# A change to a kernel

A Trainium2 kernel in raw Bass. Each change is traced through the code before it is run; then its result is given, and at the end why.

## The inputs

From the reference program:

~~~python
kernel_name = 'mk_seq_postln_d1_jaxref_r4_5f6fe2'
~~~

The reference program's inputs, by name, type and shape:

~~~text
L0_attn_x: float32 [2, 2048, 256]
L0_attn_Wq: float32 [256, 1024]
L0_attn_Wk: float32 [256, 1024]
L0_attn_Wv: float32 [256, 1024]
L0_attn_Wproj: float32 [1024, 256]
L0_attn_q_rms_w: float32 [64]
L0_attn_k_rms_w: float32 [64]
L0_attn_omega: float32 [16]
L0_attn_u: float32 [16, 64]
L0_ffn_w1_w: float32 [1024, 256]
L0_ffn_w1_s: float32 [1024]
L0_ffn_w2_w: float32 [1024, 256]
L0_ffn_w2_s: float32 [1024]
L0_ffn_h1_w: float32 [1024, 1024]
L0_ffn_h1_s: float32 [1024]
L0_ffn_h2_w: float32 [1024, 1024]
L0_ffn_h2_s: float32 [1024]
L0_ffn_w3_w: float32 [256, 1024]
L0_ffn_w3_s: float32 [256]
~~~

## The kernel

This version passes the check below. Parts that the changes do not touch are left out, as marked.

~~~python
import concourse.bass as bass
from concourse import mybir
from contextlib import ExitStack
F32 = mybir.dt.float32
F32R = mybir.dt.float32r
ACT = mybir.ActivationFunctionType
ALU = mybir.AluOpType
AX = mybir.AxisListType
B, T, C = 2, 2048, 256
H, D = 16, 64
HID = 1024
P = 128
TT = T // P
KC = C // P
QB = 512
NQB = T // QB
TQ = QB // P
NEG = -1.0e30
EPS_RMS, EPS_U, EPS_LN = 1e-5, 1e-6, 1e-5
CQ, CK, CG, CV = 0, D, 2 * D, 2 * D + 1
WCOLS = 3 * D + 2
ONE = WCOLS - 1
R_BIAS, R_SHIFT = D, 96
UNITS = [(qb, kt) for qb in range(NQB) for kt in range(TQ * (qb + 1))]
MAXES = [(qt, kc) for qt in range(TT) for kc in range(qt // TQ + 1)]
NU, NM = len(UNITS), len(MAXES)
LAG = 2
LEAD = 5
PR = 4
NPJ = TT // 2
NTR = 2 * NQB + NQB
NYM = 3
NXT = TT // 2
PAIRS = H // 2
OUTS = NQB * NYM
SOFTPLUS_PARTS = 7
GATE_PARTS = SOFTPLUS_PARTS + 2
GATE = 23
IDENT_MADE = 2
GP_CONSTANTS = 20 + H + 2
BEFORE = 2 * NU
def group_end(qb):
    return sum(1 for qt, _ in MAXES if qt // TQ <= qb)
def segment_steps(main, turned, projected, more, odd, new_x):
    extra = []
    if turned:
# ... lines 47 to 49 left out
        for v, (qt, kc) in enumerate(MAXES):
            qb = qt // TQ
            at = max(0.10 + 0.84 * v / (NM - 1), 0.01 + 0.045 * (2 * qb + 1) + 0.02)
            extra.append((at, ("max", v)))
# ... lines 54 to 63 left out
    if more:
        extra += [(0.60, ("weights",))]
    if main and not odd:
        extra += [(0.12, ("output weights",))]
    extra.sort(key=lambda e: e[0])
    length = [min(TQ, TQ * (qb + 1) - kt) for qb, kt in UNITS]
    steps, done, outs = [], 0, []
    def tile(name, u):
        if u < NU if main else u >= NU:
            steps.append((name, u % NU, not main))
        elif main and turned:
            steps.append((name, u - NU, True))
    if not main:
        steps = [step for _, step in extra]
        if not turned:
            return steps
    for u in range(LEAD if main else NU, NU + LEAD):
        tile("scores", u)
        tile("values", u - LAG)
        qb, kt = UNITS[(u - LAG) % NU]
        if main and u - LAG < NU and kt == TQ * (qb + 1) - 1:
            steps.append(("divide", qb))
            if odd:
                outs += [(u + 1 + i, ("out", qb, i)) for i in range(NYM)]
        done += length[u % NU]
        while outs and outs[0][0] <= u:
            steps.append(outs.pop(0)[1])
        while main and extra and (extra[0][0] * sum(length) <= done or u == NU + LEAD - 1):
            steps.append(extra.pop(0)[1])
    assert not outs
    return steps
def attention(nc, x, wq, wk, wv, wproj, q_rms_w, k_rms_w, omega, u, sum_dram):
    ctx = ExitStack()
    with ctx:
        def sb(name, shape, dt=F32):
            return ctx.enter_context(nc.sbuf_tensor(name, shape, dt))
        def pb(name):
            return ctx.enter_context(nc.psum_tensor(name, [P, 512], F32))
        def sem(name):
            return ctx.enter_context(nc.semaphore(name))
        ident = sb("ident", [P, P])
        ident_r = sb("ident_r", [P, P], F32R)
        mask_kq = sb("mask_kq", [P, P], F32R)
        mask_qk = sb("mask_qk", [P, P], F32R)
# ... lines 108 to 122 left out
        k_ext = [sb(f"k_ext{i}", [P, T], F32R) for i in range(2)]
        q_ext = [sb(f"q_ext{i}", [P, T], F32R) for i in range(2)]
        q_max = [sb(f"q_max{i}", [P, T], F32R) for i in range(2)]
        bias = [sb(f"bias{i}", [P, TT, NQB]) for i in range(2)]
        away = sb("away", [P, TT, NQB])
        key_no = sb("key_no", [P, TT])
        exps = sb("exps", [P, PR, QB])
        y_tok = sb("y_tok", [P, TT, P])
        yt_hi = sb("yt_hi", [P, QB], F32R)
        yt_lo = sb("yt_lo", [P, QB], F32R)
        wp_in = sb("wp_in", [P, C])
        wp_hi = sb("wp_hi", [P, C], F32R)
        wp_lo = sb("wp_lo", [P, C], F32R)
        sumsq = sb("sumsq", [P, 2, TT])
        mean_sq = sb("mean_sq", [P, 2, TT])
        rs = sb("rs", [P, 2, TT])
        power = sb("power", [P, 2 * TT])
        g = sb("g", [P, 10, TT])
        c_hi = sb("c_hi", [P, TT], F32R)
        jc_hi = sb("jc_hi", [P, TT], F32R)
        maxes = sb("maxes", [P, TT, NQB])
        neg_max = sb("neg_max", [P, TT], F32R)
        recip = sb("recip", [P, TQ])
        omega_eff = sb("omega_eff", [P, H])
        slopes = sb("slopes", [P, H])
        u_gate = sb("u_gate", [P, H, D])
        u_norm = sb("u_norm", [P, 2, H])
        half = sb("half", [P, H])
        one = sb("one", [P, KC])
        qk_w = sb("qk_w", [P, D])
        rms_in = sb("rms_in", [P, 2, D])
        ps_s = [pb(f"ps_s{i}") for i in range(2)]
        ps_m = [pb(f"ps_m{i}") for i in range(2)]
        ps_v = pb("ps_v")
        ps_p = pb("ps_p")
        ps_t = pb("ps_t")
        ps_y = pb("ps_y")
        s_par = sem("s_par")
        s_cg = sem("s_cg")
        s_cv = sem("s_cv")
        s_ce = sem("s_ce")
        s_pw = sem("s_pw")
        s_const = sem("s_const")
# ... lines 166 to 171 left out
        wg_done = sem("wg_done")
        w_done = sem("w_done")
        wp_load = sem("wp_load")
        wp_done = sem("wp_done")
        pj_full = sem("pj_full")
        pj_free = sem("pj_free")
        sq_done = sem("sq_done")
        ss_part = sem("ss_part")
        ms_done = sem("ms_done")
        rs_done = sem("rs_done")
        nrm = sem("nrm")
        gate = sem("gate")
        gate_e = sem("gate_e")
        tok_done = sem("tok_done")
        tr_full = sem("tr_full")
        tr_free = sem("tr_free")
        qk_hi = sem("qk_hi")
        dup = [[sem(f"dup{i}{qb}") for qb in range(NQB)] for i in range(2)]
        mx_full = sem("mx_full")
        mx_free = sem("mx_free")
        nm_done = sem("nm_done")
        st_full = sem("st_full")
        ex_done = sem("ex_done")
        pv_done = sem("pv_done")
        rc_done = sem("rc_done")
        y_done = sem("y_done")
        ym_full = sem("ym_full")
        ym_free = sem("ym_free")
        yt_done = sem("yt_done")
        sum_out = sem("sum_out")
        def first_bank(j):
            return (ps_y, ps_v)[j % 2]
        class Segment:
            def __init__(self, main, turned, projected, h_projected, w, h_w, slot, pair=-1, hp=0, ym=0, yt=0, ym_last=0, new_x=False, batch=0):
                self.main, self.turned, self.projected, self.h_projected = main, turned, projected, h_projected
                self.w, self.h_w, self.slot, self.other = w, h_w, slot, 1 - slot
                self.pair, self.hp, self.ym, self.yt, self.ym_last, self.new_x = pair, hp, ym, yt, ym_last, new_x
                self.batch = batch
                self.steps = segment_steps(main is not None, turned is not None, projected is not None,
                                           w is not None, slot == 1, new_x)
            def attended(self, ahead):
                return (self.turned, self.other, self.pair + self.slot) if ahead else (self.main, self.slot, self.pair)
        def over_heads(eng, begin, segment, end):
            begin()
            segment(Segment(None, None, 0, 0, 1, 1, 1))
            segment(Segment(None, 0, 1, 1, 2, 2, 1))
            def pair_of(first, hp, batch):
                g = 2 * (first + hp)
                ym = NXT * (batch + 1) + OUTS * (first + hp)
                yt = NXT * (batch + 1) + NQB * (first + hp)
                h = 2 * hp
                segment(Segment(g, g + 1, g + 2, h + 2, g + 3, h + 3, 0, first + hp, hp, ym, yt, ym, batch=batch))
                return g, h, ym, yt
            for batch in range(B):
# ... lines 226 to 231 left out
                more = batch + 1 < B
                segment(Segment(g + 1, g + 2, g + 3, h + 3, g + 4 if more else None, 0, 1, first + hp, hp, ym, yt, ym, batch=batch))
                hp = PAIRS - 1
                g, ym, yt = g + 2, ym + OUTS, yt + NQB
                if more:
                    segment(Segment(g, g + 1, g + 2, 0, g + 3, 1, 0, first + hp, hp, ym + NXT, yt + NXT, ym, new_x=True, batch=batch))
                    segment(Segment(g + 1, g + 2, g + 3, 1, g + 4, 2, 1, first + hp, hp, ym + NXT, yt + NXT, ym, batch=batch))
                else:
                    segment(Segment(g, g + 1, None, 0, None, 0, 0, first + hp, hp, ym, yt, ym, batch=batch))
                    segment(Segment(g + 1, None, None, 0, None, 0, 1, first + hp, hp, ym, yt, ym, batch=batch))
                end(batch)
        block = ctx.enter_context(nc.Block())
        @block.sync
        def _(sp):
# ... lines 246 to 248 left out
            def load_weights(n, h):
                sp.wait_ge(w_done, 1 + 2 * n)
                for dst, src in ((CQ, wq), (CK, wk), (CV, wv)):
                    sp.dma_start(w_in[:, :, dst:dst + D],
                                 src[:, bass.ds(h * D, D)].rearrange("(k p) d -> p k d", p=P)).then_inc(w_load, 16)
            def load_x_rows(batch, ym, j):
                if j >= 2:
                    sp.wait_ge(ym_full, 1 + ym + j - 1)
                row = batch * T + 2 * j * P
                sp.dma_start(x_rows[j % 2][:], x[row:row + 2 * P, :].rearrange("(t p) c -> p t c", p=P)).then_inc(xr_in[j % 2], 16)
            def load_acc(batch):
                sp.dma_start(acc[:], x[batch * T:(batch + 1) * T, :].rearrange("(t p) c -> p t c", p=P)).then_inc(x_in, 16)
            def begin():
                load_weights(0, 0)
                for j in range(NXT):
                    load_x_rows(0, 0, j)
                load_acc(0)
            def segment(sg):
                if sg.main is not None and sg.slot == 0:
                    sp.wait_ge(wp_done, 1 + 2 * sg.pair)
                    sp.dma_start(wp_in[:], wproj[bass.ds(sg.hp * P, P), :]).then_inc(wp_load, 16)
                if sg.new_x:
                    for j in range(NXT):
                        load_x_rows(1, sg.ym - NXT, j)
                for qc in range(NQB):
                    if sg.turned is not None:
                        n, s = sg.turned, sg.other
                        cols = slice(qc * QB, (qc + 1) * QB)
                        sp.wait_ge(qk_hi, 1 + 2 * NQB * n + 2 * qc + 1)
                        sp.dma_start(k_split[s][0:D, cols].bitcast(F32), k_ext[s][0:D, cols].bitcast(F32)).then_inc(dup[s][qc], 16)
                        sp.wait_ge(qk_hi, 1 + 2 * NQB * n + 2 * qc + 2)
                        sp.dma_start(q_twice[s][0:D, cols].bitcast(F32), q_max[s][0:D, cols].bitcast(F32)).then_inc(dup[s][qc], 16)
                        sp.dma_start(q_twice[s][D:P, cols].bitcast(F32), q_max[s][0:D, cols].bitcast(F32)).then_inc(dup[s][qc], 16)
                if sg.w is not None:
                    load_weights(sg.w, sg.h_w)
            def end(batch):
                for qb in range(NQB):
                    sp.wait_ge(ym_free, 1 + NXT * B + OUTS * PAIRS * (batch + 1) - NYM * (NQB - 1 - qb))
                    sp.dma_start(sum_dram[batch * T + qb * QB:batch * T + (qb + 1) * QB, :].rearrange("(t p) c -> p t c", p=P),
                                 acc[:, qb * TQ:(qb + 1) * TQ, :]).then_inc(sum_out, 16)
                sp.wait_ge(sum_out, 16 * NQB * (batch + 1))
                if batch + 1 < B:
                    load_acc(batch + 1)
            over_heads(sp, begin, segment, end)
        @block.gpsimd
        def _(gp):
            made = [0]
            def link(ins):
                made[0] += 1
                ins.then_inc(s_cg, 1)
                gp.wait_ge(s_cg, made[0])
            gp.sem_inc(w_done, 1)
            gp.sem_inc(wp_done, 1)
            link(nc.gpsimd.memset(ident[:], 0.0))
            link(nc.gpsimd.affine_select(out=ident[:], in_=ident[:], compare_op=ALU.not_equal, fill=1.0, base=0,
                                        pattern=[[-1, P]], channel_multiplier=1))
            assert made[0] == IDENT_MADE
# ... lines 306 to 320 left out
            link(nc.gpsimd.affine_select(out=mask_f[:, 1, :], in_=mask_f[:, 1, :], compare_op=ALU.is_ge, fill=NEG,
                                        base=0, pattern=[[-1, P]], channel_multiplier=1))
            link(nc.gpsimd.memset(k_tok[:, :, R_SHIFT:R_SHIFT + 1], 1.0))
            for r in range(2):
                link(nc.gpsimd.iota(q_tok[:, :, R_BIAS + r:R_BIAS + r + 1], pattern=[[-P, TT], [0, 1]], base=0,
                                   channel_multiplier=-1, allow_small_or_imprecise_dtypes=True))
            link(nc.gpsimd.memset(q_tok[:, :, R_BIAS + 2:R_BIAS + 4], 1.0))
            link(nc.gpsimd.iota(key_no[:], pattern=[[P, TT]], base=0, channel_multiplier=1,
                               allow_small_or_imprecise_dtypes=True))
            link(nc.gpsimd.iota(away[:], pattern=[[P, TT], [-QB, NQB]], base=0, channel_multiplier=1,
                               allow_small_or_imprecise_dtypes=True))
            ytok_rows = y_tok[:].rearrange("p t c -> p (t c)")
            link(nc.gpsimd.iota(ytok_rows[D:D + 2, :], pattern=[[0, NQB], [-1, QB]], base=0, channel_multiplier=0,
                               allow_small_or_imprecise_dtypes=True))
            assert made[0] == GP_CONSTANTS
            gp.wait_ge(s_cv, 2)
            nc.gpsimd.tensor_tensor(u_norm[:, 1, :], u_norm[:, 0, :], half[:], ALU.pow).then_inc(s_pw, 1)
            def split_weights(n):
                gp.wait_ge(w_load, 48 * (n + 1))
                gp.wait_ge(wg_done, n + 2)
                gp.wait_ge(pj_full, 1 + NPJ * n)
                nc.gpsimd.tensor_tensor(w_hi[:], w_in[:], one[:].unsqueeze(2).broadcast_to([P, KC, WCOLS]), ALU.mult).then_inc(w_done, 1)
                gp.wait_ge(w_done, 1 + 2 * n + 1)
                nc.gpsimd.tensor_tensor(w_lo[:], w_in[:], w_hi[:].bitcast(F32), ALU.subtract).then_inc(w_done, 1)
            def begin():
                split_weights(0)
            def segment(sg):
                for step in sg.steps:
                    if step[0] == "weights":
                        split_weights(sg.w)
                    if step[0] == "values in":
                        n = sg.turned
                        gp.wait_ge(pj_free, 1 + NPJ * (n + 1))
                        gp.wait_ge(pv_done, BEFORE + NU * (n - 1))
                        nc.gpsimd.tensor_tensor(values[sg.other][:, :, 0:D], raw[:, :, CV:CV + D],
                                                one[:, 0:1].unsqueeze(2).broadcast_to([P, TT, D]), ALU.mult).then_inc(v_in, 1)
                    if step[0] == "square":
                        n = sg.projected
                        gp.wait_ge(pj_free, 1 + NPJ * (n + 1))
                        if sg.turned is not None:
                            gp.wait_ge(tr_free, 1 + NTR * sg.turned + 2 * NQB)
                        nc.gpsimd.tensor_tensor(k_tok[:, :, 0:D], raw[:, :, CK:CK + D], raw[:, :, CK:CK + D], ALU.mult)
                        nc.gpsimd.tensor_tensor(q_tok[:, :, 0:D], raw[:, :, CQ:CQ + D], raw[:, :, CQ:CQ + D], ALU.mult).then_inc(sq_done, 1)
# ... lines 364 to 369 left out
                    if step[0] == "output weights":
                        gp.wait_ge(wp_load, 16 * (sg.pair + 1))
                        gp.wait_ge(ym_full, 1 + sg.ym_last)
                        nc.gpsimd.tensor_tensor(wp_hi[:], wp_in[:], one[:, 0:1].broadcast_to([P, C]), ALU.mult).then_inc(wp_done, 1)
                        gp.wait_ge(wp_done, 1 + 2 * sg.pair + 1)
                        nc.gpsimd.tensor_tensor(wp_lo[:], wp_in[:], wp_hi[:].bitcast(F32), ALU.subtract).then_inc(wp_done, 1)
            over_heads(gp, begin, segment, lambda batch: None)
        @block.scalar
        def _(act):
# ... lines 379 to 383 left out
            def turn_x(j, ym, bank=ps_y):
                act.wait_ge(ym_full, 1 + ym + j + 1)
                nc.scalar.activation(xt_hi[:, :, j * 2 * P:(j + 1) * 2 * P],
                                     bank[:].rearrange("p (k t) -> p k t", k=KC), ACT.Copy).then_inc(yt_done, 1)
            def begin():
                for j in range(NXT):
                    turn_x(j, 0, first_bank(j))
                act.wait_ge(s_cv, 4)
                nc.scalar.activation(g[:, 1, :], g[:, 0, :], ACT.Exp).then_inc(s_ce, 1)
            def segment(sg):
                for step in sg.steps:
                    if step[0] == "scores":
                        u_ = step[1]
                        n, slot, _ = sg.attended(step[2])
                        qb, kt = UNITS[u_]
                        off = max(0, kt - TQ * qb) * P
                        act.wait_ge(st_full, NU * n + u_ + 1)
                        act.wait_ge(pv_done, BEFORE + NU * n + u_ + 1 - PR)
                        nc.scalar.activation(exps[:, u_ % PR, off:QB], ps_s[u_ % 2][:, off:QB], ACT.Exp,
                                             bias=bias[slot][:, kt, qb:qb + 1]).then_inc(ex_done, 1)
                    if step[0] == "new x":
# ... lines 405 to 417 left out
                    if step[0] == "turn":
                        m, i = sg.turned, step[1]
                        cols = slice((i // 2) * QB, (i // 2 + 1) * QB)
                        dst = (k_ext, q_max)[i % 2][sg.other]
                        act.wait_ge(tr_full, 1 + NTR * m + i + 1)
                        nc.scalar.activation(dst[:, cols], ps_t[:], ACT.Copy).then_inc(qk_hi, 1)
                    if step[0] == "out" and step[2] == 0:
                        qb = step[1]
                        act.wait_ge(ym_full, 1 + sg.ym + NYM * qb + 1)
                        nc.scalar.activation(yt_hi[:], ps_y[:], ACT.Copy).then_inc(yt_done, 1)
            over_heads(act, begin, segment, lambda batch: None)
        @block.vector
        def _(dve):
            def softplus(link, x_ap, out_ap, part):
                e, s, z, p, r = (g[:, i, :] for i in (1, 2, 3, 4, 5))
                if part == 0:
                    link(nc.vector.tensor_scalar(s, e, 2.0, None, ALU.add))
                    link(nc.vector.reciprocal(r, s))
                if part == 1:
                    link(nc.vector.tensor_tensor(s, e, r, ALU.mult))
                    link(nc.vector.tensor_tensor(z, s, s, ALU.mult))
                if part == 2:
                    link(nc.vector.tensor_scalar(p, z, 1.0 / 15, None, ALU.mult))
                for k in {2: (13,), 3: (11, 9), 4: (7, 5), 5: (3,)}.get(part, ()):
                    link(nc.vector.scalar_tensor_tensor(p, p, 1.0 / k, z, ALU.add, ALU.mult))
                if part == 5:
                    link(nc.vector.scalar_tensor_tensor(p, p, 1.0, s, ALU.add, ALU.mult))
                if part == 6:
                    link(nc.vector.tensor_scalar(r, x_ap, 0.0, None, ALU.max))
                    link(nc.vector.scalar_tensor_tensor(out_ap, p, 2.0, r, ALU.mult, ALU.add))
            def turn_x(j, yt, bank=ps_y):
                dve.wait_ge(yt_done, yt + j + 1)
                cols = slice(j * 2 * P, (j + 1) * 2 * P)
                nc.vector.tensor_tensor(xt_lo[:, :, cols], bank[:].rearrange("p (k t) -> p k t", k=KC),
                                        xt_hi[:, :, cols].bitcast(F32), ALU.subtract).then_inc(ym_free, 1)
# ... lines 453 to 456 left out
            def link(ins):
                count[0] += 1
                ins.then_inc(s_cv, 1)
                dve.wait_ge(s_cv, count[0])
# ... lines 461 to 463 left out
            link(nc.vector.tensor_reduce(u_norm[:, 0, :], exps[:, 0:2, :].rearrange("p a (h d) -> p (a h) d", d=D), AX.X, ALU.add))
            link(nc.vector.tensor_scalar(g[:, 6, :], omega_eff[:], 0.0, None, ALU.add))
            link(nc.vector.scalar_tensor_tensor(g[:, 0, :], g[:, 6, :], -1.0, g[:, 6, :], ALU.mult, ALU.min))
            dve.wait_ge(s_ce, 1)
# ... lines 468 to 470 left out
            dve.wait_ge(s_pw, 1)
            link(nc.vector.tensor_scalar(u_norm[:, 0, :], u_norm[:, 1, :], EPS_U, None, ALU.max))
            link(nc.vector.reciprocal(u_norm[:, 1, :], u_norm[:, 0, :]))
            link(nc.vector.tensor_tensor(u_gate[:], u_gate[:], u_norm[:, 1, :].unsqueeze(2).broadcast_to([P, H, D]), ALU.mult))
            link(nc.vector.tensor_scalar(rms_in[:, 1, :], rms_in[:, 1, :], D ** -0.5, None, ALU.mult))
            link(nc.vector.tensor_tensor(u_gate[:], u_gate[:], rms_in[:, 1:2, :].broadcast_to([P, H, D]), ALU.mult))
            link(nc.vector.tensor_tensor(qk_w[:], rms_in[:, 0, :], rms_in[:, 1, :], ALU.mult))
            nc.vector.tensor_copy(ident_r[:], ident[:])
            nc.vector.tensor_copy(mask_kq[:], mask_f[:, 0, :])
            nc.vector.tensor_copy(mask_qk[:], mask_f[:, 1, :])
            rows = y_tok[:].rearrange("p t c -> p (t c)")
            for i in range(2):
                link(nc.vector.tensor_copy(q_ext[i][D:P, :], q_tok[D:P, :, R_BIAS + 4:R_BIAS + 5].broadcast_to([D, TT, P])))
                link(nc.vector.tensor_copy(q_ext[i][D:D + 2, :], rows[D:D + 2, :]))
            nc.vector.memset(mean_sq[:], 1.0).then_inc(s_const, 1)
            dve.sem_inc(wg_done, 1)
            dve.sem_inc(ms_done, 1)
            dve.sem_inc(gate, 1)
            dve.sem_inc(tr_free, 1)
            dve.sem_inc(mx_free, 2)
            dve.sem_inc(nm_done, 1)
            dve.sem_inc(y_done, 1)
            dve.sem_inc(nrm, 1)
            dve.wait_ge(s_const, 1)
            def gate_weights(n, h):
                dve.wait_ge(w_load, 48 * (n + 1))
                dve.wait_ge(wg_done, n + 1)
                nc.vector.tensor_tensor(wg_tmp[:], w_in[:, :, CK:CK + D],
                                        u_gate[:, bass.ds(h, 1), :].broadcast_to([P, KC, D]), ALU.mult).then_inc(wg_t, 1)
                dve.wait_ge(wg_t, n + 1)
                nc.vector.tensor_reduce(w_in[:, :, CG:CG + 1], wg_tmp[:], AX.X, ALU.add).then_inc(wg_done, 1)
            def begin():
                gate_weights(0, 0)
            def segment(sg):
                n, second = sg.main, sg.slot
                m, s = sg.turned, sg.other
                gcount = [0]
                def glink(ins):
                    gcount[0] += 1
                    ins.then_inc(gate, 1)
                    dve.wait_ge(gate, 1 + GATE * sg.projected + gcount[0])
                for step in sg.steps:
                    if step[0] == "weights":
# ... lines 514 to 516 left out
                    if step[0] == "bias":
                        dve.wait_ge(gate, 1 + GATE * (m + 1))
                        dve.wait_ge(ex_done, BEFORE + NU * (m - 1))
                        nc.vector.tensor_tensor(bias[s][:], away[:], k_tok[:, :, R_BIAS:R_BIAS + 1].broadcast_to([P, TT, NQB]),
                                                ALU.mult).then_inc(bias_done, 1)
                    if step[0] == "sumsq":
# ... lines 523 to 531 left out
                    if step == ("gate a", 1):
                        glink(nc.vector.tensor_tensor(q_tok[:, :, 0:D], raw[:, :, CQ:CQ + D],
                                                      rs[:, 1, :].unsqueeze(2).broadcast_to([P, TT, D]), ALU.mult))
                    if step == ("gate b", 0):
                        glink(nc.vector.tensor_tensor(k_tok[:, :, 0:D], raw[:, :, CK:CK + D],
                                                      rs[:, 0, :].unsqueeze(2).broadcast_to([P, TT, D]), ALU.mult))
                    if step == ("gate b", 1):
                        glink(nc.vector.tensor_tensor(q_tok[:, :, 0:D], q_tok[:, :, 0:D],
                                                      qk_w[:].unsqueeze(1).broadcast_to([P, TT, D]), ALU.mult))
                    c, jc = k_tok[:, :, R_BIAS], k_tok[:, :, R_BIAS + 2]
                    if step[0] == "gate c" and step[1] < SOFTPLUS_PARTS:
# ... lines 543 to 545 left out
                    if step == ("gate c", SOFTPLUS_PARTS):
                        glink(nc.vector.tensor_scalar(c, g[:, 7, :], omega_eff[:, bass.ds(sg.h_projected, 1)], None, ALU.mult))
                        glink(nc.vector.tensor_tensor(jc, c, key_no[:], ALU.mult))
                    if step == ("gate c", SOFTPLUS_PARTS + 1):
# ... lines 550 to 554 left out
                    if step[0] == "turn":
                        i = step[1]
                        cols = slice((i // 2) * QB, (i // 2 + 1) * QB)
                        dve.wait_ge(qk_hi, 1 + 2 * NQB * m + i + 1)
                        dst, hi = ((k_split[s][D:P, cols], k_ext[s]), (q_ext[s][0:D, cols], q_max[s]))[i % 2]
                        nc.vector.tensor_tensor(dst, ps_t[0:D, :], hi[0:D, cols].bitcast(F32), ALU.subtract).then_inc(tr_free, 1)
                    if step[0] == "max":
                        v = step[1]
                        qt, kc = MAXES[v]
                        width = min(QB, (qt + 1) * P - kc * QB)
                        dve.wait_ge(mx_full, NM * m + v + 1)
                        if v == 0:
                            dve.wait_ge(nm_done, 1 + NQB * m)
                        nc.vector.tensor_reduce(maxes[:, qt, kc:kc + 1], ps_m[v % 2][:, 0:width], AX.X, ALU.max).then_inc(mx_free, 1)
                    if step[0] == "negmax":
                        qb = step[1]
                        dve.wait_ge(mx_free, 2 + NM * m + group_end(qb))
                        nc.vector.tensor_reduce(neg_max[:, qb * TQ:(qb + 1) * TQ], maxes[:, qb * TQ:(qb + 1) * TQ, 0:qb + 1],
                                                AX.X, ALU.max, negate=True).then_inc(nm_done, 1)
                    if step[0] == "shift":
                        qb = step[1]
                        dve.wait_ge(tr_full, 1 + NTR * m + 2 * NQB + qb + 1)
                        nc.vector.tensor_copy(q_ext[s][R_SHIFT:R_SHIFT + 1, qb * QB:(qb + 1) * QB],
                                              ps_t[R_SHIFT:R_SHIFT + 1, :]).then_inc(tr_free, 1)
                    if step[0] == "divide":
                        qb = step[1]
                        pv = ps_v[:, 0:TQ * (D + 1)].rearrange("p (t c) -> p t c", t=TQ)
                        dve.wait_ge(pv_done, BEFORE + NU * n + len([1 for q, _ in UNITS if q <= qb]))
                        dve.wait_ge(y_done, 1 + NQB * n + qb)
                        nc.vector.reciprocal(recip[:], pv[:, :, D]).then_inc(rc_done, 1)
                        dve.wait_ge(rc_done, NQB * n + qb + 1)
                        nc.vector.tensor_tensor(y_tok[:, qb * TQ:(qb + 1) * TQ, second * D:(second + 1) * D],
                                                pv[:, :, 0:D], recip[:].unsqueeze(2).broadcast_to([P, TQ, D]), ALU.mult).then_inc(y_done, 1)
                    if step[0] == "out":
                        qb, i = step[1], step[2]
                        if i == 0:
                            dve.wait_ge(yt_done, sg.yt + qb + 1)
                            nc.vector.tensor_tensor(yt_lo[:], ps_y[:], yt_hi[:].bitcast(F32), ALU.subtract).then_inc(ym_free, 1)
                        else:
                            t0 = qb * TQ + 2 * (i - 1)
                            if qb == 0 and i == 1:
                                dve.wait_ge(x_in, 16 * (sg.batch + 1))
                            dve.wait_ge(ym_full, 1 + sg.ym + NYM * qb + i + 1)
                            nc.vector.tensor_tensor(acc[:, t0:t0 + 2, :], acc[:, t0:t0 + 2, :],
                                                    ps_y[:].rearrange("p (t c) -> p t c", t=2), ALU.add).then_inc(ym_free, 1)
            over_heads(dve, begin, segment, lambda batch: None)
        @block.tensor
        def _(pe):
            pe.wait_ge(s_cg, IDENT_MADE)
            pe.sem_inc(pj_full, 1)
            pe.sem_inc(tr_full, 1)
            pe.sem_inc(ym_full, 1)
            pe.sem_inc(pv_done, BEFORE)
            def turn_x(j, ym, batch):
                pe.wait_ge(xr_in[j % 2], 16 * (NXT // 2 * batch + j // 2 + 1))
                pe.wait_ge(ym_free, 1 + ym + (max(0, j - 1) if batch == 0 else j))
                bank = first_bank(j) if batch == 0 else ps_y
                for k in range(KC):
                    for t in range(2):
                        last = nc.tensor.transpose(bank[:, (2 * k + t) * P:(2 * k + t + 1) * P],
                                                   x_rows[j % 2][:, t, k * P:(k + 1) * P], ident[:])
                last.then_inc(ym_full, 1)
            def begin():
                for j in range(NXT):
                    turn_x(j, 0, 0)
                pe.wait_ge(s_const, 1)
            def split_product(out, pairs):
                terms = [(a, c) for (ah, al), (ch, cl) in pairs for a, c in ((ah, ch), (ah, cl), (al, ch))]
                for i, (a, c) in enumerate(terms):
                    last = nc.tensor.matmul(out, a, c, start=i == 0, stop=i == len(terms) - 1)
                return last
            def segment(sg):
                m, s = sg.turned, sg.other
                for step in sg.steps:
                    if step[0] == "new x":
                        turn_x(step[1], sg.ym - NXT, 1)
                    if step[0] == "scores":
                        u_ = step[1]
                        n, second, pair = sg.attended(step[2])
                        qb, kt = UNITS[u_]
                        diag = kt >= TQ * qb
                        off = max(0, kt - TQ * qb) * P
                        if kt == 0:
                            pe.wait_ge(tr_free, 1 + NTR * n + 2 * NQB + qb + 1)
                            pe.wait_ge(dup[second][qb], 48 * (pair + 1))
                        if u_ == 0:
                            pe.wait_ge(v_in, 1 + n + 1)
                            pe.wait_ge(bias_done, n + 1)
                        pe.wait_ge(ex_done, BEFORE + NU * n + u_ + 1 - 2)
                        out = ps_s[u_ % 2][:, off:QB]
                        q = slice(qb * QB + off, (qb + 1) * QB)
                        k = slice(kt * P, (kt + 1) * P)
                        nc.tensor.matmul(out, k_split[second][:, k], q_twice[second][:, q], start=True, stop=False)
                        last = nc.tensor.matmul(out, k_ext[second][:, k], q_ext[second][:, q], start=False, stop=not diag)
                        if diag:
                            last = nc.tensor.matmul(ps_s[u_ % 2][:, off:off + P], ident_r[:], mask_kq[:], start=False, stop=True)
                        last.then_inc(st_full, 1)
                    if step[0] == "values":
                        u_ = step[1]
                        n, second, _ = sg.attended(step[2])
                        qb, kt = UNITS[u_]
                        pe.wait_ge(ex_done, BEFORE + NU * n + u_ + 1)
                        if kt == 0:
                            pe.wait_ge(y_done, 1 + NQB * n + qb)
                        for t in range(max(0, kt - TQ * qb), TQ):
                            last = nc.tensor.matmul(ps_v[:, t * (D + 1):(t + 1) * (D + 1)],
                                                    exps[:, u_ % PR, t * P:(t + 1) * P],
                                                    values[second][:, kt, :],
                                                    start=(kt == 0 and t == 0), stop=(kt == TQ * qb + t),
                                                    skip_group_check=True)
                        last.then_inc(pv_done, 1)
                    if step[0] == "project":
# ... lines 667 to 679 left out
                    if step[0] == "turn":
                        i = step[1]
                        if i == 0:
                            pe.wait_ge(gate, 1 + GATE * (m + 1))
                        pe.wait_ge(tr_free, 1 + NTR * m + i)
                        src = (k_tok, q_tok)[i % 2]
                        for t in range(TQ):
                            last = nc.tensor.transpose(ps_t[:, t * P:(t + 1) * P], src[:, (i // 2) * TQ + t, :], ident[:])
                        last.then_inc(tr_full, 1)
                    if step[0] == "max":
                        v = step[1]
                        qt, kc = MAXES[v]
                        if kc == 0 and qt % TQ == 0:
                            pe.wait_ge(qk_hi, 1 + 2 * NQB * m + 2 * (qt // TQ) + 2)
                        pe.wait_ge(mx_free, 2 + NM * m + v + 1 - 2)
                        width = min(QB, (qt + 1) * P - kc * QB)
                        diag = kc == qt // TQ
                        last = nc.tensor.matmul(ps_m[v % 2][:, 0:width], q_max[s][:, qt * P:(qt + 1) * P],
                                                k_ext[s][:, kc * QB:kc * QB + width], start=True, stop=not diag)
                        if diag:
                            last = nc.tensor.matmul(ps_m[v % 2][:, width - P:width], ident_r[:], mask_qk[:], start=False, stop=True)
                        last.then_inc(mx_full, 1)
                    if step[0] == "shift":
                        qb = step[1]
                        pe.wait_ge(nm_done, 1 + NQB * m + qb + 1)
                        pe.wait_ge(tr_free, 1 + NTR * m + 2 * NQB + qb)
                        for t in range(TQ):
                            col = neg_max[:, qb * TQ + t:qb * TQ + t + 1]
                            last = nc.tensor.matmul(ps_t[:, t * P:(t + 1) * P], col.broadcast_to([P, P]), ident_r[:],
                                                    start=True, stop=True)
                        last.then_inc(tr_full, 1)
                    if step[0] == "out":
                        qb, i = step[1], step[2]
                        pe.wait_ge(ym_free, 1 + sg.ym + NYM * qb + i)
                        if i == 0:
                            pe.wait_ge(y_done, 1 + NQB * sg.main + qb + 1)
                            for t in range(TQ):
                                last = nc.tensor.transpose(ps_y[:, t * P:(t + 1) * P], y_tok[:, qb * TQ + t, :], ident[:])
                        else:
                            if qb == 0:
                                pe.wait_ge(wp_done, 1 + 2 * (sg.pair + 1))
                            for t in range(2):
                                tok = slice((2 * (i - 1) + t) * P, (2 * (i - 1) + t + 1) * P)
                                last = split_product(ps_y[:, t * C:(t + 1) * C], [((yt_hi[:, tok], yt_lo[:, tok]), (wp_hi[:], wp_lo[:]))])
                        last.then_inc(ym_full, 1)
            over_heads(pe, begin, segment, lambda batch: None)
NTOK = 512
NBLK = B * T // NTOK
OC = HID // P
NT = NTOK // P
STAGES = 4
AR = 4
def split_sum(nc, out, pairs):
    terms = [(a, c) for (ah, al), (ch, cl) in pairs for a, c in ((ah, ch), (ah, cl), (al, ch))]
    for i, (a, c) in enumerate(terms):
        last = nc.tensor.matmul(out, a, c, start=i == 0, stop=i == len(terms) - 1)
    return last
def stage_target(item, half, table):
    hi, lo, row, narrow = table[item]
    if narrow:
        cut = slice((row + 2 * half) * P, (row + 2 * half + 2) * P)
        return [w[:, :, cut].rearrange("p k (o c) -> p o k c", o=2) for w in (hi, lo)]
    return [w[:, 4 * half:4 * half + 4, row * P:(row + 1) * P] for w in (hi, lo)]
def ffn_up(nc, sum_dram, x1_dram, w1_w, w1_s, w2_w, w2_s, h1_w, h1_s, a_dram):
    ctx = ExitStack()
    with ctx:
        def sb(name, shape, dt=F32):
            return ctx.enter_context(nc.sbuf_tensor(name, shape, dt))
        def pb(name):
            return ctx.enter_context(nc.psum_tensor(name, [P, 512], F32))
        def sem(name):
            return ctx.enter_context(nc.semaphore(name))
        ident = sb("up_ident", [P, P])
        stage = [sb(f"up_stage{i}", [P, 8 * P]) for i in range(STAGES)]
        w1_hi, w1_lo = sb("w1_hi", [P, KC, HID], F32R), sb("w1_lo", [P, KC, HID], F32R)
# ... lines 755 to 766 left out
        gelu = sb("gelu", [P, AR, NTOK])
        ps_t = [pb(f"up_t{i}") for i in range(2)]
        ps_1 = [pb(f"up_1{i}") for i in range(2)]
        ps_2 = [pb(f"up_2{i}") for i in range(2)]
# ... lines 771 to 793 left out
        stored = [sem(f"up_stored{i}") for i in range(AR)]
        table = [(w1_hi, w1_lo, 4 * i, True) for i in range(2)] + [(w2_hi, w2_lo, 4 * i, True) for i in range(2)] \
            + [(h1_hi, h1_lo, i, False) for i in range(OC)]
        rows = [(w, slice(4 * i * P, 4 * (i + 1) * P)) for w in (w1_w, w2_w) for i in range(2)] \
            + [(h1_w, slice(i * P, (i + 1) * P)) for i in range(OC)]
        NW = 2 * len(table)
        FIRST = 8
        assert NW == FIRST + 2 * OC
        def over_blocks(eng, first_x, body):
            first_x(0)
            body(0, True, True)
            with eng.Fori(1, NBLK - 1) as i:
                body(i, True, False)
            body(NBLK - 1, False, False)
        block = ctx.enter_context(nc.Block())
        def load_x(sp, i):
            rows = sum_dram[bass.ds(i * NTOK, NTOK), :].rearrange("(t p) c -> p t c", p=P)
            if not isinstance(i, int) or i > 0:
                sp.wait_ge(x1_out, 16 * i)
            sp.dma_start(x_tok[:], rows).then_inc(x_load, 16)
        def store_x1(sp, i):
            rows = x1_dram[bass.ds(i * NTOK, NTOK), :].rearrange("(t p) c -> p t c", p=P)
            sp.wait_ge(xt_full, 2 * (i + 1))
            sp.dma_start(rows, x_tok[:]).then_inc(x1_out, 16)
        def sp_body(i, more, first):
            sp = nc.sync
            if more:
                load_x(sp, i + 1)
            for o in range(OC):
                if more and o == 3:
                    store_x1(sp, i + 1)
                sp.wait_ge(gelu_done, 2 + OC * i + o + 1)
                sp.dma_start(a_dram[o * P:(o + 1) * P, bass.ds(i * NTOK, NTOK)], gelu[:, o % AR, :]).then_inc(stored[o % AR], 16)
        @block.sync
        def _(sp):
            load_x(sp, 0)
            for i, s in enumerate((w1_s, w2_s, h1_s)):
                sp.dma_start(scale[:, i, :], s.rearrange("(o p) -> p o", p=P), allow_slow_non_contiguous=True).then_inc(par, 16)
            for i, (w, cut) in enumerate(rows):
                if i >= STAGES:
# ... lines 834 to 841 left out
        def _(gp):
            nc.gpsimd.memset(ident[:], 0.0).then_inc(made, 1)
            gp.wait_ge(made, 1)
            nc.gpsimd.affine_select(out=ident[:], in_=ident[:], compare_op=ALU.not_equal, fill=1.0, base=0,
# ... lines 846 to 848 left out
            def root(i):
                gp.wait_ge(var_done, i + 1)
                nc.gpsimd.tensor_tensor(rs[:, 1, :], rs[:, 0, :], power[:], ALU.pow).then_inc(rs_done, 1)
            def body(i, more, first):
                if more:
                    root(i + 1)
            over_blocks(gp, root, body)
        @block.scalar
        def _(act):
# ... lines 858 to 860 left out
            def weights(r):
                act.wait_ge(wt_full, r + 1)
                out = stage_target(r // 2, r % 2, table)[0]
                src = ps_t[r % 2][:].rearrange("p (o k c) -> p o k c", o=2, k=2) if table[r // 2][3] \
                    else ps_t[r % 2][:].rearrange("p (k c) -> p k c", k=4)
                nc.scalar.activation(out, src, ACT.Copy).then_inc(wt_hi, 1)
            for r in range(FIRST):
                weights(r)
            def turn_x(i):
                for e in range(2):
                    act.wait_ge(xt_full, 2 * i + e + 1)
                    nc.scalar.activation(x_hi[:, :, 2 * e * P:2 * (e + 1) * P],
                                         ps_t[e][:].rearrange("p (k t) -> p k t", k=KC), ACT.Copy).then_inc(xt_hi, 1)
            def body(i, more, first):
                for o in range(OC):
# ... lines 876 to 894 left out
        def _(dve):
# ... lines 896 to 898 left out
            def weights(r):
                dve.wait_ge(wt_hi, r + 1)
                hi, lo = stage_target(r // 2, r % 2, table)
                src = ps_t[r % 2][:].rearrange("p (o k c) -> p o k c", o=2, k=2) if table[r // 2][3] \
                    else ps_t[r % 2][:].rearrange("p (k c) -> p k c", k=4)
                nc.vector.tensor_tensor(lo, src, hi.bitcast(F32), ALU.subtract).then_inc(wt_free, 1)
            def normalise_x(i):
# ... lines 906 to 914 left out
                dve.wait_ge(bn_done, 2 * i + 2)
                nc.vector.tensor_scalar(rs[:, 0, :], mean_var[:, :, 1], EPS_LN, None, ALU.add).then_inc(var_done, 1)
                dve.wait_ge(rs_done, i + 1)
                for t in range(NT):
# ... lines 919 to 925 left out
            def turn_x(i):
                for e in range(2):
                    dve.wait_ge(xt_hi, 2 * i + e + 1)
                    cut = slice(2 * e * P, 2 * (e + 1) * P)
                    nc.vector.tensor_tensor(x_lo[:, :, cut], ps_t[e][:].rearrange("p (k t) -> p k t", k=KC),
                                            x_hi[:, :, cut].bitcast(F32), ALU.subtract).then_inc(xt_free, 1)
# ... lines 932 to 949 left out
            def weights(r):
                pe.wait_ge(staged[(r // 2) % STAGES], 16 * (r // 2 // STAGES + 1))
                if r >= 2:
                    pe.wait_ge(wt_free, r - 1)
                for q in range(4):
                    last = nc.tensor.transpose(ps_t[r % 2][:, q * P:(q + 1) * P],
                                               stage[(r // 2) % STAGES][:, (4 * (r % 2) + q) * P:(4 * (r % 2) + q + 1) * P], ident[:])
                last.then_inc(wt_full, 1)
# ... lines 958 to 960 left out
            def turn_x(i):
                pe.wait_ge(ln_done, i + 1)
                for e in range(2):
                    pe.wait_ge(xt_free, 2 * i + e + 1)
                    for k in range(KC):
                        for t in range(2):
                            last = nc.tensor.transpose(ps_t[e][:, (2 * k + t) * P:(2 * k + t + 1) * P],
                                                       x_tok[:, 2 * e + t, k * P:(k + 1) * P], ident[:])
                    last.then_inc(xt_full, 1)
# ... lines 970 to 996 left out
def ffn_down(nc, a_dram, x1_dram, h2_w, h2_s, w3_w, w3_s, out):
    ctx = ExitStack()
    with ctx:
        def sb(name, shape, dt=F32):
            return ctx.enter_context(nc.sbuf_tensor(name, shape, dt))
        def pb(name):
            return ctx.enter_context(nc.psum_tensor(name, [P, 512], F32))
        def sem(name):
            return ctx.enter_context(nc.semaphore(name))
        ident = sb("dn_ident", [P, P])
# ... lines 1007 to 1021 left out
        ps_t = [pb(f"dn_t{i}") for i in range(2)]
# ... lines 1023 to 1048 left out
        NW = 2 * len(table)
        def over_blocks(eng, split_a, body):
            split_a(0)
            body(0, True, True)
            with eng.Fori(1, NBLK - 1) as i:
                body(i, True, False)
            body(NBLK - 1, False, False)
        def weights_at(o):
            return range(2 * (o + 1), NW if o == OC - 1 else 2 * (o + 2))
        block = ctx.enter_context(nc.Block())
        def load_a(sp, i):
            sp.dma_start(a_in[:], a_dram[:, bass.ds(i * NTOK, NTOK)].rearrange("(k p) n -> p k n", p=P)).then_inc(a_load, 16)
        def sp_body(i, more, first):
            sp = nc.sync
            sp.wait_ge(sum_done, 1 + NT * i)
            sp.dma_start(x_tok[:], x1_dram[bass.ds(i * NTOK, NTOK), :].rearrange("(t p) c -> p t c", p=P)).then_inc(x_load, 16)
            if more:
                sp.wait_ge(alo_done, 1 + OC * (i + 1))
                load_a(sp, i + 1)
            sp.wait_ge(ln_done, i + 1)
            sp.dma_start(out[bass.ds(i * NTOK, NTOK), :].rearrange("(t p) c -> p t c", p=P), y[:]).then_inc(out_done, 16)
        @block.sync
        def _(sp):
            sp.dma_start(scale[:], h2_s.rearrange("(o p) -> p o", p=P), allow_slow_non_contiguous=True).then_inc(par, 16)
            sp.dma_start(scale_out[:], w3_s.partition_broadcast(P)).then_inc(par, 16)
            for i, (w, cut) in enumerate(rows):
                if i >= 2:
                    sp.wait_ge(wt_full, 2 * (i - 1))
                sp.dma_start(stage[i % 2][:], w[cut, :]).then_inc(staged[i % 2], 16)
                if i == 1:
                    load_a(sp, 0)
            over_blocks(sp, lambda i: None, sp_body)
            sp.wait_ge(out_done, 1 + 16 * NBLK)
        @block.gpsimd
        def _(gp):
            nc.gpsimd.memset(power[:], -0.5)
            nc.gpsimd.memset(ident[:], 0.0).then_inc(made, 1)
            gp.wait_ge(made, 1)
            nc.gpsimd.affine_select(out=ident[:], in_=ident[:], compare_op=ALU.not_equal, fill=1.0, base=0,
                                    pattern=[[-1, P]], channel_multiplier=1).then_inc(made, 1)
            def body(i, more, first):
                gp.wait_ge(var_done, i + 1)
                nc.gpsimd.tensor_tensor(rs[:, 1, :], rs[:, 0, :], power[:], ALU.pow).then_inc(rs_done, 1)
            over_blocks(gp, lambda i: None, body)
# ... lines 1093 to 1096 left out
            def weights(r):
                act.wait_ge(wt_full, r + 1)
                nc.scalar.activation(stage_target(r // 2, r % 2, table)[0], ps_t[r % 2][:].rearrange("p (k c) -> p k c", k=4),
                                     ACT.Copy).then_inc(wt_hi, 1)
# ... lines 1101 to 1103 left out
            def split_a(i):
                act.wait_ge(a_load, 16 * (i + 1))
                for k in range(OC):
                    if k == 0:
                        act.wait_ge(l3_full, 1 + OC * i)
                    nc.scalar.activation(a_hi[:, k, :], a_in[:, k, :], ACT.Copy).then_inc(ahi_done, 1)
# ... lines 1110 to 1124 left out
        def _(dve):
# ... lines 1126 to 1130 left out
            def weights(r):
                dve.wait_ge(wt_hi, r + 1)
                hi, lo = stage_target(r // 2, r % 2, table)
                nc.vector.tensor_tensor(lo, ps_t[r % 2][:].rearrange("p (k c) -> p k c", k=4), hi.bitcast(F32),
                                        ALU.subtract).then_inc(wt_free, 1)
# ... lines 1136 to 1138 left out
            def split_a(i, tiles=range(OC)):
                for k in tiles:
                    dve.wait_ge(ahi_done, OC * i + k + 1)
                    nc.vector.tensor_tensor(a_lo[:, k, :], a_in[:, k, :], a_hi[:, k, :].bitcast(F32), ALU.subtract).then_inc(alo_done, 1)
            def body(i, more, first):
# ... lines 1144 to 1168 left out
                dve.wait_ge(bn_done, 2 * i + 2)
                nc.vector.tensor_scalar(rs[:, 0, :], mean_var[:, :, 1], EPS_LN, None, ALU.add).then_inc(var_done, 1)
                dve.wait_ge(rs_done, i + 1)
                for t in range(NT):
# ... lines 1173 to 1181 left out
            def weights(r):
                pe.wait_ge(staged[(r // 2) % 2], 16 * (r // 4 + 1))
                if r >= 2:
                    pe.wait_ge(wt_free, r - 1)
                for q in range(4):
                    last = nc.tensor.transpose(ps_t[r % 2][:, q * P:(q + 1) * P],
                                               stage[(r // 2) % 2][:, (4 * (r % 2) + q) * P:(4 * (r % 2) + q + 1) * P], ident[:])
                last.then_inc(wt_full, 1)
# ... lines 1190 to 1219 left out
def program(nc, a, out):
    attended = nc.dram_tensor("attended", (B * T, C), F32, kind="Internal").ap()
    x1 = nc.dram_tensor("x1", (B * T, C), F32, kind="Internal").ap()
    hidden = nc.dram_tensor("hidden", (HID, B * T), F32, kind="Internal").ap()
    attention(nc, a["L0_attn_x"], a["L0_attn_Wq"], a["L0_attn_Wk"], a["L0_attn_Wv"], a["L0_attn_Wproj"],
              a["L0_attn_q_rms_w"], a["L0_attn_k_rms_w"], a["L0_attn_omega"], a["L0_attn_u"], attended)
    ffn_up(nc, attended, x1, a["L0_ffn_w1_w"], a["L0_ffn_w1_s"], a["L0_ffn_w2_w"], a["L0_ffn_w2_s"], a["L0_ffn_h1_w"],
           a["L0_ffn_h1_s"], hidden)
    ffn_down(nc, hidden, x1, a["L0_ffn_h2_w"], a["L0_ffn_h2_s"], a["L0_ffn_w3_w"], a["L0_ffn_w3_s"], out)
SHAPES = {"L0_attn_x": (B * T, C), "L0_attn_Wq": (C, H * D), "L0_attn_Wk": (C, H * D), "L0_attn_Wv": (C, H * D),
# ... lines 1230 to 1233 left out
def kernel(**inputs):
# ... lines 1235 to 1240 left out
    for name, shape in SHAPES.items():
        a = _np.ascontiguousarray(inputs[name]).reshape(shape)
        arrays[f"in_{name}_dram"] = a
        aps[name] = nc.dram_tensor(f"in_{name}_dram", a.shape, _mybir.dt.from_np(a.dtype), kind="ExternalInput").ap()
    out = nc.dram_tensor("out_0_dram", (B * T, C), _mybir.dt.float32, kind="ExternalOutput").ap()
# ... lines 1246 to 1249 left out
~~~

## The check

Each version is built for the chip and then run in the instruction-level simulator with its race detector on. The run must end, and the outputs must be finite and agree with the reference within bounds. A version can fail by a data race, a semaphore race, a deadlock, NaN or inf, wrong values, a read of memory that it has not written, or a refusal by the build. The simulator fills memory that was never written with NaN and refuses most reads of bytes that still belong to an earlier tile.

## Change 1, to the kernel above

~~~diff
--- before.py
+++ after.py
@@ -141,7 +141,8 @@
         c_hi = sb("c_hi", [P, TT], F32R)
         jc_hi = sb("jc_hi", [P, TT], F32R)
         maxes = sb("maxes", [P, TT, NQB])
-        neg_max = sb("neg_max", [P, TT], F32R)
+        neg_max = sb("neg_max", [P, TT])
+        shift_rows = sb("shift_rows", [TQ, 2, P], F32R)
         recip = sb("recip", [P, TQ])
         omega_eff = sb("omega_eff", [P, H])
         slopes = sb("slopes", [P, H])
@@ -190,6 +191,8 @@
         mx_full = sem("mx_full")
         mx_free = sem("mx_free")
         nm_done = sem("nm_done")
+        row_made = sem("row_made")
+        row_in = [sem(f"row_in{i}") for i in range(2)]
         st_full = sem("st_full")
         ex_done = sem("ex_done")
         pv_done = sem("pv_done")
@@ -281,6 +284,11 @@
                         sp.dma_start(q_twice[s][D:P, cols].bitcast(F32), q_max[s][0:D, cols].bitcast(F32)).then_inc(dup[s][qc], 16)
                 if sg.w is not None:
                     load_weights(sg.w, sg.h_w)
+                if sg.turned is not None:
+                    for qb in range(NQB):
+                        sp.wait_ge(row_made, NQB * sg.turned + qb + 1)
+                        sp.dma_start(q_ext[sg.other][R_SHIFT:R_SHIFT + 1, qb * QB:(qb + 1) * QB].bitcast(F32).rearrange("o (t p) -> o t p", t=TQ),
+                                     shift_rows[:, qb % 2, :].bitcast(F32)).then_inc(row_in[qb % 2], 16)
             def end(batch):
                 for qb in range(NQB):
                     sp.wait_ge(ym_free, 1 + NXT * B + OUTS * PAIRS * (batch + 1) - NYM * (NQB - 1 - qb))
@@ -489,6 +497,8 @@
             dve.sem_inc(tr_free, 1)
             dve.sem_inc(mx_free, 2)
             dve.sem_inc(nm_done, 1)
+            for done in row_in:
+                dve.sem_inc(done, 16)
             dve.sem_inc(y_done, 1)
             dve.sem_inc(nrm, 1)
             dve.wait_ge(s_const, 1)
@@ -574,8 +584,10 @@
                     if step[0] == "shift":
                         qb = step[1]
                         dve.wait_ge(tr_full, 1 + NTR * m + 2 * NQB + qb + 1)
-                        nc.vector.tensor_copy(q_ext[s][R_SHIFT:R_SHIFT + 1, qb * QB:(qb + 1) * QB],
-                                              ps_t[R_SHIFT:R_SHIFT + 1, :]).then_inc(tr_free, 1)
+                        dve.wait_ge(row_in[qb % 2], 16 + 16 * (NQB // 2 * m + qb // 2))
+                        nc.vector.tensor_copy(shift_rows[:, qb % 2, :], ps_t[0:TQ, 0:P]).then_inc(row_made, 1)
+                        dve.wait_ge(row_made, NQB * m + qb + 1)
+                        dve.sem_inc(tr_free, 1)
                     if step[0] == "divide":
                         qb = step[1]
                         pv = ps_v[:, 0:TQ * (D + 1)].rearrange("p (t c) -> p t c", t=TQ)
@@ -635,7 +647,7 @@
                         diag = kt >= TQ * qb
                         off = max(0, kt - TQ * qb) * P
                         if kt == 0:
-                            pe.wait_ge(tr_free, 1 + NTR * n + 2 * NQB + qb + 1)
+                            pe.wait_ge(row_in[qb % 2], 16 + 16 * (NQB // 2 * n + qb // 2 + 1))
                             pe.wait_ge(dup[second][qb], 48 * (pair + 1))
                         if u_ == 0:
                             pe.wait_ge(v_in, 1 + n + 1)
@@ -703,11 +715,7 @@
                         qb = step[1]
                         pe.wait_ge(nm_done, 1 + NQB * m + qb + 1)
                         pe.wait_ge(tr_free, 1 + NTR * m + 2 * NQB + qb)
-                        for t in range(TQ):
-                            col = neg_max[:, qb * TQ + t:qb * TQ + t + 1]
-                            last = nc.tensor.matmul(ps_t[:, t * P:(t + 1) * P], col.broadcast_to([P, P]), ident_r[:],
-                                                    start=True, stop=True)
-                        last.then_inc(tr_full, 1)
+                        nc.tensor.transpose(ps_t[0:TQ, 0:P], neg_max[:, qb * TQ:(qb + 1) * TQ], ident[:]).then_inc(tr_full, 1)
                     if step[0] == "out":
                         qb, i = step[1], step[2]
                         pe.wait_ge(ym_free, 1 + sg.ym + NYM * qb + i)
~~~

### Trace

1. Hunks in order.
 - `neg_max` changes from F32R to F32. `shift_rows` [4, 2, 128] F32R is added.
 - Semaphores `row_made` and `row_in[0..1]` are added.
 - SP: after `load_weights`, four DMAs go from `shift_rows` slot qb%2 to `q_ext` row 96.
 - DVE start: each `row_in` is seeded with 16.
 - DVE "shift": a wait on `row_in`, a copy of `ps_t[0:4, 0:128]`, a wait on `row_made`, then `sem_inc(tr_free, 1)`.
 - PE "scores": the wait on `tr_free` becomes a wait on `row_in`.
 - PE "shift": four broadcast matmuls become one transpose.

2. Transpose legality and values. The input `neg_max[:, qb*4:qb*4+4]` is [128, 4] F32 and `ident` is F32, so the dtypes agree. Output is `in.T @ identity` = [4, 128] at partitions 0..3 of `ps_t`, one bank. Row t, column p is `neg_max[p, 4qb+t]`. The old product put the same value on every partition at column t*128+p, and row 96 was copied. The DMA destination `(t p) -> t p` puts `shift_rows[t, ., p]` at qb*512+t*128+p, the same position.

3. Rounding. Formerly the reduction rounded into F32R. Now the F32 maximum passes the transpose and the DVE copy writes F32R. The DMA bitcasts both sides to F32, so nothing is cast, which HWDGE could not do. The matmul reads bytes that an F32R write produced. The score shift cancels in the division as before.

4. DMA pattern. The destination is [1, 4, 128] from one partition, later steps 128 and 1 inside that row (qb=3 ends at 2048 = T). The source is [4, 128], partitions from dim 0. Both hold 512 elements and neither steps partitions in a later dim. Could the builder object to the extra leading 1? Printed lines do not settle it; the counts match and runs are 512 bytes. This remains a small risk.

5. `row_in` counts. Parity 0, m=0: seed 16. qb=0 on DVE waits 16+16*(0+0)=16, met. The DMA raises it to 32. PE scores n=0, qb=0 wait 16+16*1=32. qb=2 on DVE waits 32, then the DMA gives 48; PE waits 48. Head m=1, qb=0: DVE waits 16+16*2=48. Middle, m=10, qb=3 on parity 1: DVE waits 16+16*21=352, PE 368. Last, m=31, qb=3: DVE 16+16*63=1024, PE 1040, the final value. DVE waits for every earlier DMA of that parity before the copy that releases the next, so at most one DMA is in flight per semaphore. Partial increments cannot mix.

6. Does seeding a semaphore that DMAs also raise break a rule? The Trainium skill's DMA page asks for a dedicated semaphore that is 0 at first DMA use. Here the sole seed is ordered before the first DMA through DVE and `row_made`. The final `sp.wait_ge(out_done, 1 + 16 * NBLK)` in `ffn_down` needs a non-DMA unit in a DMA semaphore too, so the checked build admits that kind of mixture. No wait becomes ambiguous.

7. `row_made`: DVE raises it once per shift; SP waits 4m+qb+1 and DVE waits the same. First 1, last 4*31+4=128. The final `tr_free` increment follows that wait, so the PSUM read is complete before PE may reuse `ps_t`. Twelve `tr_free` increments per head remain, matching NTR=12. Sequencer increment against earlier engine increments: PE's shift already waited for all earlier ones, and DVE waited for its `tr_full`.

8. The removed wait on `tr_free` in "scores" also covered DVE's writes of `k_split[D:P]` and `q_ext[0:D]`. PE's own earlier shift step waits `tr_free >= 1 + NTR*m + 8 + qb`, hence all eight turns complete. The removed cover survives. Row 96 itself is covered by `row_in`.

9. WAR on `q_ext[s]` row 96: head m-2 read it in scores issued before this shift on PE. The Trainium skill's TensorE page says matmuls complete in program order, so `tr_full` of the transpose implies those reads ended; then DVE, `row_made`, SP. The initial fill by DVE is waited through `link`. WAR on `neg_max`: DVE waits `tr_full` before the next head's reduction of those columns. WAR on `shift_rows`: the `row_in` wait.

10. Deadlock: DVE at shift 2 waits for row DMA 0, which SP issues only after all dup DMAs, any new-x loads and `load_weights`. Turns sit near 0.01+0.045i (from the "max" formula), up to about 0.33, and PE's shift 0 needs all eight turns anyway. `load_weights(w)` waits `w_done >= 1+2w`, the previous segment's split. In the new-x segment `load_x_rows` j=7 waits for PE `turn_x(5)`. If that step stood after shift 2, DVE could block SP and PE.

11. That placement is in lines left out. However, DVE's `gate_weights` at the 0.60 "weights" step already waits `w_load >= 48*(w+1)`, whose DMAs SP issues after those same loads. Max v=23, the last of group 2, is at 0.10+0.84*23/39 = 0.595, so negmax 2 and shift 2 fall at about 0.60 or later. The old code thus already demanded SP past `load_weights` at about that point.

12. SP's later work: it now stays in a segment until shift 3. The next `wp_in` load serves "output weights" at 0.12 of the next segment, after every engine's shift 3. `end(batch)` waits on outs of its own segment, which need nothing later from SP. Ahead scores at the segment end need rows 0 and 1 only; PE shift 3 waits for shift 2, which depends on row DMA 0, already issued. No cycle forms.

13. Space. Printed attention tiles before the change sum to 82392 B per partition. The fifteen omitted lines match the otherwise used names: `k_split` and `q_twice` 32768, `acc` 16384, `xt` 32768, `raw` 12416, token tiles 16384, `values` 8320, `x_rows` 4096, weights 4656, `wg_tmp` 512, `mask_f` 1024, together 129328 with inferred shapes. Total 211720; adding 1024 gives 212744, just below the limit of about 212,800. Padding of `recip` and `one` costs tens of bytes. It fits, barely, on inferred shapes.

14. Weighing: counts, values and ordering close. The riskiest access is the row DMA into `q_ext` before scores, closed by `pe.wait_ge(row_in[qb % 2], 16 + 16 * (NQB // 2 * n + qb // 2 + 1))`. Residual risks are a refusal over space or DMA shape, then the hidden step placement. The forecast is a pass.

Verdict before the run: it passes the check (chance of passing: 80 in 100).

### Result

The version passed the check. It also gave the right result on a Trainium2 chip.

## Why change 1 passed

A near version failed with a semaphore race:

~~~text
SemaphoreRace: DVE (I-4230) waits for semaphore $142 row_in >= 32, which can be met by SP (I-104) (incremented it to 32) and also by SP (I-106) (incremented it to 48): on hardware the wait may pass after either.
~~~

From that version to this one:

~~~diff
--- before.py
+++ after.py
@@ -193,5 +193,5 @@
         nm_done = sem("nm_done")
         row_made = sem("row_made")
-        row_in = sem("row_in")
+        row_in = [sem(f"row_in{i}") for i in range(2)]
         st_full = sem("st_full")
         ex_done = sem("ex_done")
@@ -289,5 +289,5 @@
                         sp.wait_ge(row_made, NQB * sg.turned + qb + 1)
                         sp.dma_start(q_ext[sg.other][R_SHIFT:R_SHIFT + 1, qb * QB:(qb + 1) * QB].bitcast(F32).rearrange("o (t p) -> o t p", t=TQ),
-                                     shift_rows[:, qb % 2, :].bitcast(F32)).then_inc(row_in, 16)
+                                     shift_rows[:, qb % 2, :].bitcast(F32)).then_inc(row_in[qb % 2], 16)
             def end(batch):
                 for qb in range(NQB):
@@ -498,5 +498,6 @@
             dve.sem_inc(mx_free, 2)
             dve.sem_inc(nm_done, 1)
-            dve.sem_inc(row_in, 16)
+            for done in row_in:
+                dve.sem_inc(done, 16)
             dve.sem_inc(y_done, 1)
             dve.sem_inc(nrm, 1)
@@ -584,5 +585,5 @@
                         qb = step[1]
                         dve.wait_ge(tr_full, 1 + NTR * m + 2 * NQB + qb + 1)
-                        dve.wait_ge(row_in, 16 + 16 * (NQB * m + qb - 1))
+                        dve.wait_ge(row_in[qb % 2], 16 + 16 * (NQB // 2 * m + qb // 2))
                         nc.vector.tensor_copy(shift_rows[:, qb % 2, :], ps_t[0:TQ, 0:P]).then_inc(row_made, 1)
                         dve.wait_ge(row_made, NQB * m + qb + 1)
@@ -647,5 +648,5 @@
                         off = max(0, kt - TQ * qb) * P
                         if kt == 0:
-                            pe.wait_ge(row_in, 16 + 16 * (NQB * n + qb + 1))
+                            pe.wait_ge(row_in[qb % 2], 16 + 16 * (NQB // 2 * n + qb // 2 + 1))
                             pe.wait_ge(dup[second][qb], 48 * (pair + 1))
                         if u_ == 0:
~~~

The riskiest place is the completion count of the row DMAs. With two slots in `shift_rows`, DVE can release row 1 before row DMA 0 has landed, so two DMAs can be in flight.

The near version counted both on one `row_in`. Its DVE wait for qb=2, m=0 was 16+16*(0+2-1)=32. The message says that this >= 32 can be met by I-104 (to 32) and also by I-106 (to 48). By the DMA page of the Trainium skill, up to 16 engines complete independently, so increments of both DMAs can fill the count before DMA 0 has landed. DVE could then overwrite slot 0 while it is still being read. That version's chip behaviour is not run.

Here `.then_inc(row_in[qb % 2], 16)` gives each slot its own semaphore. `dve.wait_ge(row_in[qb % 2], 16 + 16 * (NQB // 2 * m + qb // 2))` stands before the copy that releases the slot's next DMA. For parity 0 it waits 16, 32, 48, each the full total of the earlier DMAs of that slot, so at most one DMA per semaphore is in flight. PE waits 32 for row 0 and 48 for row 2. The deciding rule, one semaphore per in-flight slot, comes from that page, and the message shows the checker refusing an uncounted increment that is ordered neither after the wait nor after the increments it counted.

The trace in hindsight. The forecast was right. Step 5 decided it: for each parity, DVE waits for the full count before the copy that releases the next DMA, "so at most one DMA is in flight per semaphore". This is what the near version lacked. The run settles three open doubts: the destination view with a leading 1 (step 4), the seed of 16 on a semaphore that DMAs also raise (step 6), and whether the tiles fit (step 13). The sum of 212744 bytes in step 13 rested on inferred shapes of tiles left out, and the run shows only that the tiles fit. Steps 10 and 11 rested on the placement of turn, negmax, shift and new-x steps in left-out lines; the pass shows that no deadlock follows.

To carry over. When a change moves data by DMA through a ring of slots, count how many DMAs can be in flight on one semaphore. Where a wait does not count one of them, and that one is ordered neither after the wait nor after the counted ones, give each slot its own, and check that the producer waits for that slot's full count before it releases the slot's next DMA.
